# A change to a kernel

A Trainium2 kernel in raw Bass. Each change is traced through the code before it is run; then its result is given, and at the end why.

## The inputs

From the reference program:

~~~python
kernel_name = 'mk_sandwich_d1_jaxref_r2_9a5a61'
~~~

The reference program's inputs, by name, type and shape:

~~~text
L0_attn_x: float32 [2, 4096, 512]
L0_attn_w_qkv: float32 [1536, 512]
L0_attn_w_proj: float32 [512, 512]
L0_attn_b_proj: float32 [512]
L0_ffn_Wq: float32 [512, 512]
L0_ffn_Wk: float32 [512, 512]
L0_ffn_Wv: float32 [512, 512]
L0_ffn_Wqa: float32 [512, 64]
L0_ffn_Wqb: float32 [64, 512]
L0_ffn_Wka: float32 [512, 64]
L0_ffn_Wkb: float32 [64, 512]
L0_ffn_Wg1a: float32 [512, 16]
L0_ffn_Wg1b: float32 [16, 512]
L0_ffn_bg1: float32 [512]
L0_ffn_Wg2a: float32 [512, 16]
L0_ffn_Wg2b: float32 [16, 512]
L0_ffn_bg2: float32 [512]
L0_ffn_We: float32 [512, 4]
L0_ffn_Wga: float32 [512, 64]
L0_ffn_Wgb: float32 [64, 512]
L0_ffn_norm_w: float32 [64]
L0_ffn_Wo: float32 [512, 512]
~~~

## The kernel

This version passes the check below. Parts that the changes do not touch are left out, as marked.

~~~python
import concourse.bass as bass
from concourse import mybir
from contextlib import ExitStack
BATCH, SEQ, C = 2, 4096, 512
P = 128
KT = C // P
TILES = SEQ // P
GT = 4
GROUPS = TILES // GT
H1, D1 = 16, 32
H2, D2 = 8, 64
PAIRS = H2 // 2
NEXP = 4
REGION = 13060
PATHS = 1 + NEXP
LORA, GLR = 64, 16
# ... lines 17 to 21 left out
W_SCALE = 64.0
QZ_SCALE = 64.0
TINY = 1e-30
LS_SCALE = 16.0
# ... lines 26 to 37 left out
L_COLS = 2 * P + NEXP
def sandwich_kernel(nc, x_d, wqkv_d, wproj_d, bproj_d, wb_d, wl_d, ws_d, wo_d, nw_d, consts_d, out_d):
    f32, f16 = mybir.dt.float32, mybir.dt.float16
    ALU = mybir.AluOpType
    ACT = mybir.ActivationFunctionType
    X = mybir.AxisListType.X
# ... lines 44 to 49 left out
    with ExitStack() as ctx:
        def sb(name, *shape, dt=f32):
            return ctx.enter_context(nc.sbuf_tensor(name, [P, *shape], dt))
        wqk = sb("wqk", 2, KT, 2 * C, dt=f16)
        bproj = sb("bproj", C)
        wb = sb("wb", 2, KT, 3 * C, dt=f16)
        wl = sb("wl", 2, KT, L_COLS, dt=f16)
        ws = sb("ws", 2, 5, C, dt=f16)
        wo = sb("wo", 2, KT, C, dt=f16)
# ... lines 59 to 66 left out
        ident, causal, centred, halves = const("ident"), const("causal"), const("centred"), const("halves")
        blocks, score, one_rows = const("blocks"), const("score"), const("one_rows")
        mix = sb("mix", 2, KT, C, dt=f16)
        bias16 = sb("bias16", C, dt=f16)
        rk, ksum_q = sb("rk", KT), sb("ksum_q", KT)
        kden = sb("kden", KT, P)
        region = sb("region", REGION)
        region2 = sb("region2", REGION2)
        cursor = [0, 0]
        def cut(*shape, own=0, dt=f32):
            n = 1
            for k in shape:
                n *= k
            words = n // 2 if dt == f16 else n
            a = (region, region2)[own][:, cursor[own]:cursor[own] + words]
            cursor[own] += words
            if dt == f16:
                a = a.bitcast(f16)
            if len(shape) == 1:
                return a
            names = "abcd"[:len(shape)]
            return a.rearrange(f"p ({' '.join(names)}) -> p {' '.join(names)}", **dict(zip(names, shape)))
# ... lines 89 to 94 left out
        cursor[0] = 0
        moment = cut(KT, C)
        ctxT = cut(KT, P)
        cursor[0] = 2 * GT * C
        w_in = cut(KT, 2 * C)
        cursor[0] = 2 * GT * C
        mix_f = cut(KT, C)
        cursor[0] = 0
        qz, xn = cut(C), cut(2, C, dt=f16)
        xnT, qz16 = cut(2, KT, P, dt=f16), cut(2, KT, P, dt=f16)
# ... lines 105 to 107 left out
        ls16 = gch[:, 0:2 * C].bitcast(f16).rearrange("p (x a b) -> p x a b", x=2, a=2)
        v, vm = cut(2, C), cut(NEXP, C)
        ep1, em1, ep2, em2 = cut(C), cut(C), cut(C), cut(C)
        q1g, k1g, q2g, k2g = ep1, em1, ep2, em2
# ... lines 112 to 123 stand in the diff
        x4 = cut(GT, C, own=1)
        kacc = cut(2, C, own=1)
        assert cursor[1] <= REGION2, cursor
        cursor[1] = 0
# ... lines 128 to 130 left out
        cursor[1] = 0
# ... lines 132 to 134 left out
        decay = sb("decay", PAIRS, PATHS)
        exs = sb("exs", 2, PAIRS, PATHS, 2)
        og, og16, ogT = sb("og", C), sb("og16", 2, C, dt=f16), sb("ogT", 2, KT, P, dt=f16)
        osq = junk = og
# ... lines 139 to 145 stand in the diff
        xmean, wsum = sb("xmean", 1), sb("wsum", KT)
        lnv = sb("lnv", 3, 1)
        rstd = sb("rstd", 3, 1)
        lnv1, rstd1 = sb("lnv1", 1), sb("rstd1", 1)
# ... lines 150 to 156 stand in the diff
        bank = [psum[:, i, :] for i in range(8)]
        bank16 = [x.bitcast(f16) for x in bank]
        sems = {}
        def S(name):
            if name not in sems:
                sems[name] = ctx.enter_context(nc.semaphore(name))
            return sems[name]
        CREDITS = {
            "scalar": ["xT4_full", "kh_ok", "q_read", "xh_ok",
                       "xnT_ok", "low1_ok", "labi_ok", "lexp_ok", "abs_ok", "ex_ok", "ln_ok", "sig_ok",
# ... lines 167 to 178 stand in the diff
                S(name)
        def cur(n):
            return n + 2
        def prev(n):
            return n + 1
# ... lines 184 to 237 left out
        def _(pe):
            mm = nc.tensor.matmul
# ... lines 240 to 242 left out
            def mm3(out, lhs, rhs, start, stop):
# ... lines 244 to 261 stand in the diff
                if again:
# ... lines 263 to 268 left out
            def low_rank(n):
                pe.wait_ge(S("xnT_ok"), cur(n))
                for part in range(2):
                    for g in range(KT):
                        last = mm3(bank[7][:, part * P:(part + 1) * P], lambda x: wl[:, x, g, part * P:(part + 1) * P],
                            lambda x: xnT[:, x, g, :], g == 0, g == KT - 1)
                last.then_inc(S("low_pe"), 1)
# ... lines 276 to 288 stand in the diff
                mm(out, low[:, which, :], ws[:, 0, k, :], start=True, stop=False)
                return mm(out, low[:, which, :], ws[:, 1, k, :], start=False, stop=True)
            def gates(n):
                pe.wait_ge(S("low_ok"), cur(n))
                pe.wait_ge(S("am1_ok"), prev(n))
                pe.wait_ge(S("am2_ok"), prev(n))
                for k, which in ((0, 1), (1, 1), (2, 0)):
                    last = second(bank[4 + k], which, k)
                last.then_inc(S("g_pe"), 1)
            def wide(n, where, w0, done):
                for g in range(KT):
                    last = mm3(bank[where], lambda x: xnT[:, x, g, :], lambda x: wb[:, x, g, w0:w0 + C], g == 0, g == KT - 1)
                last.then_inc(S(done), 1)
# ... lines 302 to 329 stand in the diff
                    f = slice(pr * P, (pr + 1) * P)
                    for x in range(2):
                        mm(bank[1][:, pr * 10:pr * 10 + 2], ls16[:, x, 0, f], halves16[:, :], start=(x == 0), stop=(x == 1))
                    for x in range(2):
                        last = mm(bank[1][:, pr * 10 + 2:pr * 10 + 10], ls16[:, x, 1, f],
                                  hm[:, :, :].rearrange("p e h -> p (e h)"), start=(x == 0), stop=(x == 1))
# ... lines 336 to 348 stand in the diff
                    for odd in range(2):
                        h = slice(odd * D2, odd * D2 + D2)
                        last = mm(bank[where[odd]][:, pr * P:(pr + 1) * P], kT[h, pr, :], qT[h, pr, :], start=True, stop=True)
                last.then_inc(S("a_pe"), 1)
            def state_products(n, p, ahead):
                pe.wait_ge(S("vm_ok"), cur(n))
# ... lines 355 to 360 left out
                pe.wait_ge(S("e2_ok"), cur(n))
                if ahead:
                    pe.wait_ge(S("x1_ok"), cur(n + 1))
# ... lines 364 to 381 stand in the diff
                for pr in range(PAIRS):
                    for odd in range(2):
                        h = 2 * pr + odd
                        last = mm(bank[7][:, h * D2:(h + 1) * D2], am1[:, odd, pr, :], v[:, p, h * D2:(h + 1) * D2],
                                  start=False, stop=True, skip_group_check=True)
                last.then_inc(S("o_pe"), 1)
            def og_transpose(n):
                pe.wait_ge(S("og_ok"), cur(n))
# ... lines 390 to 399 left out
            def step(n, p, front=True, back=True, ahead=True):
                m, mp = n - 1, 1 - p
                if front:
                    low_rank(n)
# ... lines 404 to 425 stand in the diff
                    half_sums(n)
                if ahead:
# ... lines 428 to 436 left out
            with batches(pe) as b:
# ... lines 438 to 499 left out
                for g in range(KT):
# ... lines 501 to 507 stand in the diff
                step(n0, 0, back=False)
# ... lines 509 to 514 left out
        def _(act):
# ... lines 516 to 524 left out
            def rstd_of(n, k, src, eps):
                ac(junk[:, :], src, ACT.Square, accum_out=ss[:, k, :]).then_inc(S(f"ss{k}_ok"), 1)
                act.wait_ge(S(f"ss{k}_ok"), n + 1)
                ac(lnv[:, k, :], ss[:, k, :], ACT.Ln, bias=eps[:, :], scale=1.0 / C).then_inc(S(f"lnv{k}_ok"), 1)
                act.wait_ge(S(f"lnv{k}_ok"), n + 1)
                ac(rstd[:, k, :], lnv[:, k, :], ACT.Exp, scale=-0.5).then_inc(S(f"rstd{k}"), 1)
            def to_cols(n, dst, where, k, done):
                act.wait_ge(S("tr_pe"), n * 4 + 2 + k)
                ac(dst.rearrange("p a b -> p (a b)"), bank[where], ACT.Copy).then_inc(S(done), 1)
            def ahead_centre(n, p):
                act.wait_ge(S(f"xb{p}_in"), loads(n, p))
                ac(junk[:, :], xb[:, p, :], ACT.Copy, scale=1.0 / C, accum_out=xmean[:, :]).then_inc(S("xmean_ok"), 1)
                act.wait_ge(S("xmean_ok"), n + 1)
# ... lines 538 to 544 stand in the diff
                act.wait_ge(S("rstd1"), n + 1)
                act.wait_ge(S("t_pe"), prev(n))
                ac(xn[:, 0], x1[:, p, :], ACT.Copy, scale=rstd[:, 1, :]).then_inc(S("xnh_ok"), 1)
            def ahead_full(n, p):
                act.wait_ge(S("t_pe"), cur(n))
                act.wait_ge(S("q1_pe"), prev(n))
                ac(xnT.rearrange("p x a b -> p (x a b)"), bank16[7], ACT.Copy).then_inc(S("xnT_ok"), 1)
# ... lines 552 to 560 stand in the diff
                up, down = slice(0, LORA), slice(LORA, P)
# ... lines 562 to 564 left out
                ac(low[down, 3, :], parts[down, 1, :], ACT.Copy, scale=LOW_SCALE).then_inc(S("low1_ok"), 1)
            def front_label(n):
                act.wait_ge(S("lab_ok"), n + 1)
                act.wait_ge(S("rx_pe"), prev(n))
                ac(lab_i[:, :], ident16[:, :], ACT.Copy, scale=lab[:, :]).then_inc(S("labi_ok"), 1)
# ... lines 570 to 582 left out
            def front_sig_high(n):
                act.wait_ge(S("ls_ok"), cur(n))
                ac(ls16[:, 0].rearrange("p a b -> p (a b)"), logsig[:, 0:2, :].rearrange("p a b -> p (a b)"), ACT.Copy,
                   scale=LS_SCALE).then_inc(S("lsh_ok"), 1)
            def front_sig(n):
                ac(logsig[:, 2, :], logsig[:, 2, :], ACT.Exp).then_inc(S("sig_ok"), 1)
            def front_v(n, p):
                act.wait_ge(S("v_pe"), cur(n))
                ac(v[:, p, :], bank[1], ACT.Copy, scale=1.0 / W_SCALE).then_inc(S("v_ok"), 1)
            def front_ke(n):
                act.wait_ge(S("kd_ok"), cur(n))
                ac(kd, kd, ACT.Exp).then_inc(S("ke_ok"), 1)
            def front_exps(n):
                act.wait_ge(S("cum1_pe"), cur(n))
                act.wait_ge(S("tr_pe"), n * 4 + 1)
                act.wait_ge(S("u_pe"), prev(n))
# ... lines 599 to 606 stand in the diff
                ac(exs[:, p, :, :, :].rearrange("p a b c -> p (a b c)"), bank[1][:, 0:PAIRS * 10], ACT.Exp,
                   scale=1.0 / LS_SCALE).then_inc(S("exs_ok"), 1)
            def front_transposed(n):
# ... lines 610 to 624 stand in the diff
                act.wait_ge(S("oln_ok"), n + 1)
                ac(ors[:, :], oln[:, :], ACT.Exp, scale=-0.5).then_inc(S("ors_ok"), 1)
            def back_og(n):
                act.wait_ge(S("og_pe"), cur(n))
                act.wait_ge(S("wo_pe"), prev(n))
# ... lines 630 to 633 left out
            def step(n, p, front=True, back=True, ahead=True):
                m = n - 1
                if front:
                    front_low(n)
                    front_v(n, p)
                    front_label(n)
# ... lines 640 to 653 stand in the diff
                if back:
# ... lines 655 to 672 left out
            with batches(act) as b:
# ... lines 674 to 687 left out
                def query(g, m):
# ... lines 689 to 691 left out
                    ac(q4[:, :, m, :], bank[3].rearrange("p (t c) -> p t c", t=GT), ACT.Relu,
                       scale=1.0 / W_SCALE).then_inc(S("q_read"), 1)
# ... lines 694 to 738 left out
                n0 = b * TILES
# ... lines 740 to 755 left out
        def _(pool):
# ... lines 757 to 773 left out
            def row_sums(w, rows):
                half = C // 2
# ... lines 776 to 824 left out
            def add_keys(u):
# ... lines 826 to 839 stand in the diff
                nc.gpsimd.tensor_tensor(am1[:, :, :, :], am1[:, :, :, :], am2[:, :, :, :], ALU.add).then_inc(S("am_ok"), 1)
            def front_vm(n, p):
                pool.wait_ge(S("v_ok"), cur(n))
# ... lines 843 to 849 stand in the diff
                nc.gpsimd.tensor_tensor(kd.rearrange("p (h d) -> p h d", h=H2), kd.rearrange("p (h d) -> p h d", h=H2),
                                        kfac[:, :].unsqueeze(2).to_broadcast([P, H2, D2]), ALU.mult).then_inc(S("kr_ok"), 1)
                pool.wait_ge(S("e2_ok"), cur(n))
                pool.wait_ge(S("kr_ok"), cur(n))
                nc.gpsimd.tensor_tensor(k2g, kd, em2, ALU.mult).then_inc(S("k2g_ok"), 1)
            def front_state(n):
                pool.wait_ge(S("decay_ok"), n + 1)
# ... lines 857 to 872 stand in the diff
                    front_k2(n)
                    front_state(n)
            for b in range(BATCH):
# ... lines 876 to 891 left out
                n0 = b * TILES
# ... lines 893 to 899 left out
        def _(dve):
# ... lines 901 to 921 left out
            def heads(ap):
                return ap.rearrange("p (h d) -> p h d", h=H2)
            def wide(ap, n):
                return ap.unsqueeze(2).to_broadcast([ap.shape[0], ap.shape[1], n])
            def split(n, dst, src, high, done):
                ve.tensor_copy(dst[:, 0], src).then_inc(S(high), 1)
                dve.wait_ge(S(high), n + 1)
                ve.tensor_tensor(dst[:, 1], src, dst[:, 0], ALU.subtract).then_inc(S(done), 1)
            def ahead_residual(n, p, again=True):
                if again:
# ... lines 932 to 938 stand in the diff
            def back_masks(n):
# ... lines 940 to 946 stand in the diff
                dve.wait_ge(S("a_pe"), n * 2 + 3)
                dve.wait_ge(S("am_ok"), prev(n))
# ... lines 949 to 952 left out
            def back_carry1(n):
                dve.wait_ge(S("u_pe"), cur(n))
# ... lines 955 to 969 stand in the diff
                g, g_low, g_copy = slice(ROW_G, ROW_ONE), slice(0, 2 * GLR), slice(2 * GLR, 4 * GLR)
# ... lines 971 to 974 left out
                ve.tensor_scalar(low[g_copy, 1, :], parts[g, 0, :], LOW_SCALE, None, ALU.mult)
# ... lines 976 to 982 stand in the diff
                ve.tensor_scalar(ldiff[:, :], logits, lmax[:, :], None, ALU.subtract).then_inc(S("ldiff_ok"), 1)
# ... lines 984 to 996 stand in the diff
                dve.wait_ge(S("rr_ok"), n + 1)
                ve.tensor_scalar(rq[:, :], rr[:, :], D2 ** -0.5, None, ALU.mult).then_inc(S("rq_ok"), 1)
# ... lines 999 to 1011 stand in the diff
                dve.wait_ge(S("sil_ok"), prev(n))
                ve.scalar_tensor_tensor(flat(logsig), psum[:, 4:7, :].rearrange("p a b -> p (a b)"), 0.0, gch,
                                        ALU.min, ALU.subtract).then_inc(S("ls_ok"), 1)
            def front_sil(n, p):
                dve.wait_ge(S("sig_ok"), cur(n))
                ve.tensor_tensor(sil[:, p, :], bank[6], logsig[:, 2, :], ALU.mult).then_inc(S("sil_ok"), 1)
            def front_lslow(n):
                dve.wait_ge(S("lsh_ok"), n + 1)
                ve.scalar_tensor_tensor(flat(ls16[:, 1]), flat(logsig[:, 0:2, :]), LS_SCALE, flat(ls16[:, 0]),
# ... lines 1021 to 1032 stand in the diff
                dve.wait_ge(S("ksum_ok"), n + 1)
                ve.reciprocal(krec[:, :], ksum[:, :]).then_inc(S("krec_ok"), 1)
                dve.wait_ge(S("krec_ok"), n + 1)
                ve.tensor_scalar(kfac[:, :], krec[:, :], rr[:, :], None, ALU.mult).then_inc(S("kfac_ok"), 1)
            def front_gated_1(n):
# ... lines 1038 to 1044 stand in the diff
                dve.wait_ge(S("rq_ok"), n + 1)
                ve.scalar_tensor_tensor(q2g, bank[4], rq[:, :], ep2, ALU.mult, ALU.mult).then_inc(S("q2g_ok"), 1)
            def front_decay(n, p):
                dve.wait_ge(S("exs_ok"), cur(n))
                dve.wait_ge(S("state_ok"), prev(n))
                ve.tensor_tensor(decay[:, :, :], exs[:, 1 - p, :, :, 1], exs[:, p, :, :, 0], ALU.mult).then_inc(S("decay_ok"), 1)
            def ahead_qz(n, p):
# ... lines 1052 to 1058 stand in the diff
                dve.wait_ge(S("y_pe"), prev(n))
                split(n, qz16.rearrange("p x a b -> p x (a b)"), qz[:, :], "qzh_ok", "qz_ok")
            def back_norm(n):
                dve.wait_ge(S("osq_ok"), cur(n))
# ... lines 1063 to 1069 stand in the diff
            def back_split(n):
                dve.wait_ge(S("ogf_ok"), n + 1)
                dve.wait_ge(S("og_pe"), prev(n))
                split(n, og16[:, :, :], og[:, :], "ogh_ok", "og_ok")
            def back_out(n, p):
# ... lines 1075 to 1077 left out
                ve.scalar_tensor_tensor(ob[:, p, :], bank[7], rstd[:, 2, :], x1[:, p, :], ALU.mult, ALU.add).then_inc(S("out_ok"), 1)
            def step(n, p, front=True, back=True, ahead=True):
                m, mp = n - 1, 1 - p
# ... lines 1081 to 1087 left out
                    front_label(n)
# ... lines 1089 to 1103 stand in the diff
                    back_gated(m, mp)
# ... lines 1105 to 1121 left out
            with batches(dve) as b:
# ... lines 1123 to 1173 left out
                dve.wait_ge(S("ctx_pe"), b * 2 + 2)
# ... lines 1175 to 1182 stand in the diff
                n0 = b * TILES
                dve.wait_ge(S("mix_ok"), b * 2 + 1)
                ve.scalar_tensor_tensor(flat(mix[:, 1]), flat(mix_f), W_SCALE, flat(mix[:, 0]), ALU.mult, ALU.subtract).then_inc(S("mix_ok"), 1)
# ... lines 1186 to 1196 left out
def layouts(i):
    import numpy as np
    def tiles(w):
        return np.ascontiguousarray(w.reshape(w.shape[0] // P, P, w.shape[1]).transpose(1, 0, 2))
    a = {k: np.asarray(v) for k, v in i.items()}
    low = np.zeros((C, L_COLS), np.float32)
    low[:, 0:LORA] = a["L0_ffn_Wga"]
    low[:, ROW_G:ROW_G + GLR] = a["L0_ffn_Wg1a"]
    low[:, ROW_G + GLR:ROW_ONE] = a["L0_ffn_Wg2a"]
    low[:, P:P + LORA] = a["L0_ffn_Wqa"]
    low[:, P + LORA:2 * P] = a["L0_ffn_Wka"]
    low[:, 2 * P:] = a["L0_ffn_We"]
    second = np.zeros((P, 5, C), np.float32)
    for gate, (w, bias) in enumerate((("L0_ffn_Wg1b", "L0_ffn_bg1"), ("L0_ffn_Wg2b", "L0_ffn_bg2"))):
        for rows in range(0, ROW_ONE, 2 * GLR):
            second[rows + gate * GLR:rows + gate * GLR + GLR, gate] = a[w]
        second[ROW_ONE:ROW_ONE + 2, gate] = a[bias]
    for k, w in ((2, "L0_ffn_Wgb"), (3, "L0_ffn_Wqb"), (4, "L0_ffn_Wkb")):
        second[0:LORA, k] = second[LORA:, k] = a[w]
    cst = np.zeros((P, N_CONSTS), np.float32)
    s, t = np.arange(P)[:, None], np.arange(P)[None, :]
    def put(name, value):
        lo, hi = CONSTS[name]
# ... lines 1220 to 1230 left out
    return {
        "x": np.ascontiguousarray(a["L0_attn_x"].reshape(BATCH * SEQ, C)),
        "wqkv": tiles(a["L0_attn_w_qkv"].T),
        "wproj": tiles(a["L0_attn_w_proj"].T),
        "bproj": np.ascontiguousarray(np.broadcast_to(a["L0_attn_b_proj"][None], (P, C))),
        "wb": tiles(np.concatenate([a["L0_ffn_Wq"], a["L0_ffn_Wk"], a["L0_ffn_Wv"]], 1)),
        "wl": tiles(low),
        "ws": second,
        "wo": tiles(a["L0_ffn_Wo"]),
        "nw": np.ascontiguousarray(np.tile(a["L0_ffn_norm_w"], 2)[:, None]),
        "consts": cst,
    }
def kernel(**inputs):
    import numpy as np
# ... lines 1245 to 1253 left out
~~~

## The check

Each version is built for the chip and then run in the instruction-level simulator with its race detector on. The run must end, and the outputs must be finite and agree with the reference within bounds. A version can fail by a data race, a semaphore race, a deadlock, NaN or inf, wrong values, a read of memory that it has not written, or a refusal by the build. The simulator fills memory that was never written with NaN and refuses most reads of bytes that still belong to an earlier tile.

## Change 1, to the kernel above

~~~diff
--- before.py
+++ after.py
@@ -112,12 +112,13 @@
         kd = cut(C)
         q1T, k1T, q2T, k2T = cut(PAIRS, P), cut(PAIRS, P), cut(PAIRS, P), cut(PAIRS, P)
         assert cursor[0] <= REGION, cursor
-        qm = cut(NEXP, PAIRS, P, own=1)
         am1, am2 = cut(2, PAIRS, P, own=1), cut(2, PAIRS, P, own=1)
-        state = cut(PAIRS, PATHS, P, own=1)
-        carry = cut(PAIRS, PATHS, D2, own=1)
         sil, x1 = cut(2, C, own=1), cut(2, C, own=1)
-        loaded_at = cursor[1]
+        state0, statex = cut(PAIRS, P, own=1), cut(PAIRS, NEXP * D2, own=1)
+        carry0, carryx = cut(PAIRS, P, own=1), cut(PAIRS, NEXP * D2, own=1)
+        osum = cut(C, own=1)
+        loaded_at = max(cursor[1], KT * 3 * C + KT * L_COLS + 5 * C)
+        cursor[1] = loaded_at
         xb, qb, ob = cut(2, C, own=1), cut(2, KT, P, own=1), cut(2, C, own=1)
         assert cursor[1] <= REGION2, cursor
         cursor[1] = loaded_at
@@ -139,7 +140,6 @@
         same_c, same_d = sb("same_c", P), sb("same_d", P, dt=f16)
         ones16 = sb("ones16", P, dt=f16)
         centred16, halves16 = sb("centred16", P, dt=f16), sb("halves16", 2, dt=f16)
-        mb = sb("mb", NEXP, P)
         lab_i = sb("lab_i", P, dt=f16)
         eps_z, eps_y = sb("eps_z", 1), sb("eps_y", 1)
         ss = sb("ss", 3, 1)
@@ -150,7 +150,7 @@
         st1, mv1 = sb("st1", 6), sb("mv1", 2)
         ones = sb("ones", 1)
         lmax, ldiff, lexp, lsum, rr, rq = sb("lmax", 1), sb("ldiff", 4), sb("lexp", 4), sb("lsum", 1), sb("rr", 1), sb("rq", 1)
-        lscore, lab, m4, hm = sb("lscore", 4), sb("lab", 1), sb("m4", 4), sb("hm", NEXP, 2, dt=f16)
+        lscore, lab, m4, hm = sb("lscore", 4), sb("lab", 1), sb("m4", 2, 4), sb("hm", NEXP, 2, dt=f16)
         kmax, ksum, krec, kfac = sb("kmax", H2), sb("ksum", H2), sb("krec", H2), sb("kfac", H2)
         oms, oln, ors = sb("oms", H2), sb("oln", H2), sb("ors", H2)
         psum = ctx.enter_context(nc.psum_tensor("psum", [P, 8, 512], f32))
@@ -167,12 +167,12 @@
                        "v_ok", "ke_ok", "e1_ok", "e2_ok", "exs_ok", "q1T_ok", "k1T_ok", "q2T_ok", "k2T_ok",
                        "osq_ok", "ogT_ok", "z_ok", "xc_ok", "xnh_ok", "x1m_ok"],
             "vector": ["xn8_ok", "xf_ok", "kl_ok", "low_ok", "x1_ok", "xn_ok", "am1_ok", "am2_ok", "carry1_ok", "carry_ok", "ldiff_ok",
-                       "same_ok", "mb_ok", "ls_ok", "lsl_ok", "sil_ok", "kd_ok", "k1g_ok", "q1g_ok", "q2g_ok",
+                       "same_ok", "osum_ok", "ls_ok", "lsl_ok", "sil_ok", "kd_ok", "k1g_ok", "q1g_ok", "q2g_ok",
                        "qz_ok", "on_ok", "og_ok", "out_ok", "hm_ok"],
             "tensor": ["xT4_pe", "q_pe", "k_pe", "moment_pe", "y_pe", "tr_pe", "a_pe", "t_pe", "u_pe", "low_pe",
-                       "inter_pe", "rx_pe", "route_pe", "g_pe", "o_pe", "k2_pe", "q1_pe", "q2_pe", "cum1_pe", "cum_pe", "sum_pe",
+                       "ia_pe", "ib_pe", "inter_pe", "rx_pe", "route_pe", "g_pe", "o_pe", "k2_pe", "q1_pe", "q2_pe", "cum1_pe", "cum_pe", "sum_pe",
                        "den_pe", "og_pe", "wo_pe", "v_pe"],
-            "gpsimd": ["kacc_ok", "qm_ok", "am_ok", "vm_ok", "kr_ok", "k2g_ok", "state_ok"],
+            "gpsimd": ["kacc_ok", "am_ok", "vm_ok", "kr_ok", "k2g_ok", "state_ok"],
         }
         for names in CREDITS.values():
             for name in names:
@@ -244,18 +244,20 @@
                 mm(out, lhs(0), rhs(0), start=start, stop=False)
                 mm(out, lhs(0), rhs(1), start=False, stop=False)
                 return mm(out, lhs(1), rhs(0), start=False, stop=stop)
-            def den(n, p, ahead=True):
+            def den(n, p, ahead=True, back=True):
                 pe.wait_ge(S(f"qb{p}_in"), loads(n, p))
+                if back:
+                    pe.wait_ge(S("sel_ok"), (n - 2) * 8 + 8)
                 if ahead:
                     pe.wait_ge(S("carry_ok"), n)
                 for g in range(KT):
-                    last = mm(bank[3][:, g * P:(g + 1) * P], kden[:, g, :], qb[:, p, g, :], start=True, stop=True)
+                    last = mm(bank[0][:, g * P:(g + 1) * P], kden[:, g, :], qb[:, p, g, :], start=True, stop=True)
                 last.then_inc(S("den_pe"), 1)
             def y_mm(n):
                 pe.wait_ge(S("qz_ok"), cur(n))
-                mm(bank[3], ones16[:, :], bias16[:, :], start=True, stop=False)
+                mm(bank[0], ones16[:, :], bias16[:, :], start=True, stop=False)
                 for g in range(KT):
-                    last = mm3(bank[3], lambda x: qz16[:, x, g, :], lambda x: mix[:, x, g, :], False, g == KT - 1)
+                    last = mm3(bank[0], lambda x: qz16[:, x, g, :], lambda x: mix[:, x, g, :], False, g == KT - 1)
                 last.then_inc(S("y_pe"), 1)
             def xn_transpose(n, again=True):
                 pe.wait_ge(S("xn_ok"), cur(n))
@@ -276,13 +278,13 @@
             def route(n):
                 pe.wait_ge(S("am1_ok"), prev(n))
                 for g in range(KT):
-                    last = mm3(bank[0][:, P:P + NEXP], lambda x: xnT[:, x, g, :], lambda x: wl[:, x, g, 2 * P:],
+                    last = mm3(bank[2][:, 0:NEXP], lambda x: xnT[:, x, g, :], lambda x: wl[:, x, g, 2 * P:],
                                g == 0, g == KT - 1)
                 last.then_inc(S("route_pe"), 1)
             def label_bc(n):
                 pe.wait_ge(S("labi_ok"), cur(n))
-                pe.wait_ge(S("ldiff_ok"), cur(n))
-                mm(bank[0][:, 0:P], ones16[:, :], lab_i[:, :], start=True, stop=True).then_inc(S("rx_pe"), 1)
+                pe.wait_ge(S("low_ok"), cur(n))
+                mm(bank[7][:, 2 * P:3 * P], ones16[:, :], lab_i[:, :], start=True, stop=True).then_inc(S("rx_pe"), 1)
             def second(out, which, k):
                 if which == 1:
                     return mm(out, low[:, 1, :], ws[:, 0, k, :], start=True, stop=True)
@@ -302,28 +304,35 @@
             def project_v(n):
                 pe.wait_ge(S("carry1_ok"), prev(n))
                 wide(n, 1, 2 * C, "v_pe")
-            def project_k2(n):
-                pe.wait_ge(S("v_ok"), cur(n))
-                second(bank[1], 3, 4).then_inc(S("k2_pe"), 1)
-            def project_k(n):
-                pe.wait_ge(S("mb_ok"), cur(n))
+            def project_k2(n, back):
+                pe.wait_ge(S("carry_ok"), prev(n))
+                if back:
+                    pe.wait_ge(S("sel_ok"), (n - 1) * 8 + 4)
+                second(bank[3], 3, 4).then_inc(S("k2_pe"), 1)
+            def project_k(n, back):
+                pe.wait_ge(S("ldiff_ok"), cur(n))
+                if back:
+                    pe.wait_ge(S("sel_ok"), (n - 1) * 8 + 4)
                 for g in range(KT):
-                    mm3(bank[0], lambda x: xnT[:, x, g, :], lambda x: wb[:, x, g, C:2 * C], g == 0, g == KT - 1)
+                    mm3(bank[2], lambda x: xnT[:, x, g, :], lambda x: wb[:, x, g, C:2 * C], g == 0, g == KT - 1)
             def project_q2(n):
                 pe.wait_ge(S("ls_ok"), cur(n))
                 second(bank[4], 2, 3).then_inc(S("q2_pe"), 1)
             def project_q1(n):
                 pe.wait_ge(S("ls_ok"), cur(n))
                 wide(n, 5, 0, "q1_pe")
-            def cumulate(n):
+            def cumulate(n, back):
+                pe.wait_ge(S("v_ok"), cur(n))
+                if back:
+                    pe.wait_ge(S("sel_ok"), (n - 1) * 8 + 8)
                 pe.wait_ge(S("lsl_ok"), cur(n))
                 pe.wait_ge(S("same_ok"), cur(n))
                 pe.wait_ge(S("hm_ok"), cur(n))
                 pe.wait_ge(S("kd_ok"), cur(n))
                 pe.wait_ge(S("carry_ok"), prev(n))
                 for gate, weights, done in ((0, centred16[:, :], "cum1_pe"), (1, same_d[:, :], "cum_pe")):
-                    mm(bank[1 + gate], weights, ls16[:, 0, gate, :], start=True, stop=False)
-                    mm(bank[1 + gate], weights, ls16[:, 1, gate, :], start=False, stop=True).then_inc(S(done), 1)
+                    mm(bank[1 + 2 * gate], weights, ls16[:, 0, gate, :], start=True, stop=False)
+                    mm(bank[1 + 2 * gate], weights, ls16[:, 1, gate, :], start=False, stop=True).then_inc(S(done), 1)
             def half_sums(n):
                 pe.wait_ge(S("e1_ok"), cur(n))
                 for pr in range(PAIRS):
@@ -336,13 +345,13 @@
                 last.then_inc(S("sum_pe"), 1)
             def transposes(n):
                 pe.wait_ge(S("sil_ok"), cur(n))
-                for src, where, ready in ((q1g, 5, "q1g_ok"), (k1g, 0, "k1g_ok"), (q2g, 4, "q2g_ok"), (k2g, 6, "k2g_ok")):
+                for src, where, ready in ((q1g, 5, "q1g_ok"), (k1g, 2, "k1g_ok"), (q2g, 4, "q2g_ok"), (k2g, 6, "k2g_ok")):
                     pe.wait_ge(S(ready), cur(n))
                     for g in range(PAIRS):
                         last = nc.tensor.transpose(bank[where][:, g * P:(g + 1) * P], src[:, g * P:(g + 1) * P], ident)
                     last.then_inc(S("tr_pe"), 1)
             def scores(n, path):
-                kT, qT, where, k_ready, q_ready = ((k1T, q1T, (0, 5), "k1T_ok", "q1T_ok"), (k2T, q2T, (4, 6), "k2T_ok", "q2T_ok"))[path]
+                kT, qT, where, k_ready, q_ready = ((k1T, q1T, (2, 5), "k1T_ok", "q1T_ok"), (k2T, q2T, (4, 6), "k2T_ok", "q2T_ok"))[path]
                 pe.wait_ge(S(q_ready), cur(n))
                 pe.wait_ge(S(k_ready), cur(n))
                 for pr in range(PAIRS):
@@ -364,18 +373,31 @@
                 for pr in range(PAIRS):
                     for odd in range(2):
                         h = 2 * pr + odd
-                        last = mm(psum[odd * D2:odd * D2 + D2, 2 + pr // 2, (pr % 2) * 256:(pr % 2) * 256 + 256],
+                        last = mm(psum[odd * D2:odd * D2 + D2, 3 * (pr // 2), (pr % 2) * 256:(pr % 2) * 256 + 256],
                                   k2g[:, h * D2:(h + 1) * D2], vm[:, :, h * D2:(h + 1) * D2], start=True, stop=True)
                 last.then_inc(S("u_pe"), 1)
-            def inter(n):
+            def inter(n, front):
+                pe.wait_ge(S("state_ok"), cur(n))
+                pe.wait_ge(S("q2T_ok"), cur(n))
+                pe.wait_ge(S("am1_ok"), cur(n))
+                pe.wait_ge(S("carry_ok"), cur(n))
+                if front:
+                    pe.wait_ge(S("ldiff_ok"), cur(n + 1))
+                for half, done in ((0, "ia_pe"), (1, "ib_pe")):
+                    if half and front:
+                        pe.wait_ge(S("v_ok"), cur(n + 1))
+                    for head in (0, 3, 2, 1):
+                        pr, odd = 2 * half + head // 2, head % 2
+                        h = slice(odd * D2, odd * D2 + D2)
+                        last = mm(psum[:, 2 - 2 * half + head // 2, odd * 256:odd * 256 + 256], q2T[h, pr, :], statex[h, pr, :],
+                                  start=True, stop=True)
+                    last.then_inc(S(done), 1)
                 pe.wait_ge(S("out_ok"), prev(n))
-                pe.wait_ge(S("state_ok"), cur(n))
-                pe.wait_ge(S("qm_ok"), cur(n))
+                if front:
+                    pe.wait_ge(S("same_ok"), cur(n + 1))
                 for pr in range(PAIRS):
-                    for path in range(PATHS):
-                        q = q1T[:, pr, :] if path == 0 else qm[:, path - 1, pr, :]
-                        last = mm(bank[7][:, pr * P:(pr + 1) * P], q, state[:, pr, path, :],
-                                  start=(pr == 0 and path == 0), stop=False, skip_group_check=True)
+                    last = mm(bank[7][:, pr * P:(pr + 1) * P], q1T[:, pr, :], state0[:, pr, :],
+                              start=(pr == 0), stop=False, skip_group_check=True)
                 last.then_inc(S("inter_pe"), 1)
             def intra(n, p):
                 pe.wait_ge(S("am_ok"), cur(n))
@@ -404,22 +426,22 @@
                     route(n)
                     project_v(n)
                     gates(n)
-                    project_k2(n)
                     label_bc(n)
                 if back:
-                    inter(m)
+                    inter(m, front)
                     intra(m, mp)
                 if front:
-                    project_k(n)
+                    project_k2(n, back)
+                    project_k(n, back)
                 if ahead:
-                    den(n + 1, mp)
+                    den(n + 1, mp, back=back)
                 if front:
                     project_q1(n)
                 if back:
                     og_transpose(m)
                 if front:
                     project_q2(n)
-                    cumulate(n)
+                    cumulate(n, back)
                 if back:
                     out_mm(m)
                 if front:
@@ -501,7 +523,7 @@
                     mm(bank[(1, 2, 3, 4)[g]], ctxT[:, g, :], wproj[:, g, :], start=True, stop=True).then_inc(S("mix_pe"), 1)
                 pe.wait_ge(S("mix_f_ok"), b + 1)
                 n0 = b * TILES
-                den(n0, 0, ahead=False)
+                den(n0, 0, ahead=False, back=False)
                 pe.wait_ge(S("mix_ok"), b * 2 + 2)
                 y_mm(n0)
                 xn_transpose(n0, again=False)
@@ -538,7 +560,7 @@
                 ac(xb[:, p, :], xb[:, p, :], ACT.Identity, bias=xmean[:, :], scale=-1.0).then_inc(S("xc_ok"), 1)
             def ahead_norm1(n):
                 act.wait_ge(S("y_pe"), cur(n))
-                rstd_of(n, 0, bank[3], eps_y)
+                rstd_of(n, 0, bank[0], eps_y)
             def ahead_norm2(n, p):
                 act.wait_ge(S("x1_ok"), cur(n))
                 rstd_of(n, 1, x1[:, p, :], zero_eps)
@@ -552,9 +574,9 @@
                 ac(x1[:, p, :], x1[:, p, :], ACT.Identity, bias=xmean[:, :]).then_inc(S("x1m_ok"), 1)
             def ahead_z(n):
                 act.wait_ge(S("den_pe"), cur(n))
-                ac(bank[3], bank[3], ACT.Ln, bias=eps_z[:, :]).then_inc(S("zln_ok"), 1)
+                ac(bank[0], bank[0], ACT.Ln, bias=eps_z[:, :]).then_inc(S("zln_ok"), 1)
                 act.wait_ge(S("zln_ok"), n + 1)
-                ac(bank[3], bank[3], ACT.Exp, scale=-1.0).then_inc(S("z_ok"), 1)
+                ac(bank[0], bank[0], ACT.Exp, scale=-1.0).then_inc(S("z_ok"), 1)
             def front_low(n):
                 act.wait_ge(S("low_pe"), cur(n))
                 act.wait_ge(S("q2_pe"), prev(n))
@@ -599,8 +621,8 @@
                 ac(ep1, bank[1], ACT.Exp, scale=1.0 / LS_SCALE)
                 ac(em1, bank[1], ACT.Exp, scale=-1.0 / LS_SCALE).then_inc(S("e1_ok"), 1)
                 act.wait_ge(S("cum_pe"), cur(n))
-                ac(ep2, bank[2], ACT.Exp, scale=1.0 / LS_SCALE)
-                ac(em2, bank[2], ACT.Exp, scale=-1.0 / LS_SCALE).then_inc(S("e2_ok"), 1)
+                ac(ep2, bank[3], ACT.Exp, scale=1.0 / LS_SCALE)
+                ac(em2, bank[3], ACT.Exp, scale=-1.0 / LS_SCALE).then_inc(S("e2_ok"), 1)
             def front_exs(n, p):
                 act.wait_ge(S("sum_pe"), cur(n))
                 act.wait_ge(S("state_ok"), prev(n))
@@ -610,15 +632,14 @@
                 act.wait_ge(S("inter_pe"), prev(n))
                 act.wait_ge(S("a_pe"), n * 2 + 1)
                 to_cols(n, q1T, 5, 0, "q1T_ok")
-                to_cols(n, k1T, 0, 1, "k1T_ok")
+                to_cols(n, k1T, 2, 1, "k1T_ok")
             def front_transposed2(n):
-                act.wait_ge(S("qm_ok"), prev(n))
                 to_cols(n, q2T, 4, 2, "q2T_ok")
                 to_cols(n, k2T, 6, 3, "k2T_ok")
             def back_square(n):
-                act.wait_ge(S("o_pe"), cur(n))
+                act.wait_ge(S("osum_ok"), cur(n))
                 act.wait_ge(S("og_ok"), prev(n))
-                ac(osq[:, :], bank[7], ACT.Square).then_inc(S("osq_ok"), 1)
+                ac(osq[:, :], osum, ACT.Square).then_inc(S("osq_ok"), 1)
             def back_rms(n):
                 act.wait_ge(S("oms_ok"), n + 2)
                 ac(oln[:, :], oms[:, :], ACT.Ln, bias=zero_eps[:, :], scale=1.0 / D2).then_inc(S("oln_ok"), 1)
@@ -640,14 +661,12 @@
                     front_gates(n, 0)
                     front_router(n)
                     front_gates(n, 1)
+                    front_sig_high(n)
+                if back:
+                    back_square(m)
+                    back_rms(m)
+                if front:
                     front_ke(n)
-                if back:
-                    back_square(m)
-                if front:
-                    front_sig_high(n)
-                if back:
-                    back_rms(m)
-                if front:
                     front_sig(n)
                 if ahead:
                     ahead_z(n + 1)
@@ -826,14 +845,6 @@
                 pool.wait_ge(S("kl_ok"), cur(u))
                 pool.wait_ge(S("kacc_ok"), prev(u))
                 nc.gpsimd.tensor_tensor(kacc, kacc, k16, ALU.add).then_inc(S("kacc_ok"), 1)
-            def back_qm(n):
-                pool.wait_ge(S("q2T_ok"), cur(n))
-                pool.wait_ge(S("mb_ok"), cur(n))
-                pool.wait_ge(S("state_ok"), cur(n))
-                pool.wait_ge(S("inter_pe"), prev(n))
-                for e in range(NEXP):
-                    last = nc.gpsimd.tensor_tensor(qm[:, e, :, :], q2T, mb[:, e, :].unsqueeze(1).to_broadcast([P, PAIRS, P]), ALU.mult)
-                last.then_inc(S("qm_ok"), 1)
             def back_am(n):
                 pool.wait_ge(S("am2_ok"), cur(n))
                 pool.wait_ge(S("am1_ok"), cur(n))
@@ -843,7 +854,7 @@
                 pool.wait_ge(S("hm_ok"), cur(n))
                 wait_alone(pool, S("u_pe"), prev(n))
                 for e in range(NEXP):
-                    last = nc.gpsimd.tensor_scalar(vm[:, e, :], v[:, p, :], m4[:, e:e + 1], 1.0, ALU.mult, ALU.mult)
+                    last = nc.gpsimd.tensor_scalar(vm[:, e, :], v[:, p, :], m4[:, p, e:e + 1], 1.0, ALU.mult, ALU.mult)
                 last.then_inc(S("vm_ok"), 1)
             def front_k2(n):
                 pool.wait_ge(S("kfac_ok"), n + 1)
@@ -857,16 +868,12 @@
                 pool.wait_ge(S("inter_pe"), prev(n))
                 pool.wait_ge(S("carry_ok"), prev(n))
                 pool.wait_ge(S("vm_ok"), cur(n))
-                for odd, done in ((0, "state_half"), (1, "state_ok")):
-                    h = slice(odd * D2, odd * D2 + D2)
-                    if odd:
-                        pool.wait_ge(S("state_half"), n + 1)
-                    nc.gpsimd.tensor_tensor(state[h, :, :, h], carry[h, :, :, :],
-                                            decay[h, :, :].unsqueeze(3).to_broadcast([D2, PAIRS, PATHS, D2]),
-                                            ALU.mult).then_inc(S(done), 1)
+                nc.gpsimd.tensor_tensor(state0, carry0, decay[:, :, 0].unsqueeze(2).to_broadcast([P, PAIRS, P]), ALU.mult)
+                nc.gpsimd.tensor_tensor(statex.rearrange("p a (e d) -> p a e d", e=NEXP), carryx.rearrange("p a (e d) -> p a e d", e=NEXP),
+                                        decay[:, :, 1:PATHS].unsqueeze(3).to_broadcast([P, PAIRS, NEXP, D2]),
+                                        ALU.mult).then_inc(S("state_ok"), 1)
             def step(n, p, front=True, back=True):
                 if back:
-                    back_qm(n - 1)
                     back_am(n - 1)
                 if front:
                     front_vm(n, p)
@@ -932,7 +939,7 @@
                     dve.wait_ge(S("out_ok"), n)
                 dve.wait_ge(S("rstd0"), n + 1)
                 dve.wait_ge(S("xc_ok"), cur(n))
-                ve.scalar_tensor_tensor(x1[:, p, :], bank[3], rstd[:, 0, :], xb[:, p, :], ALU.mult, ALU.subtract).then_inc(S("x1_ok"), 1)
+                ve.scalar_tensor_tensor(x1[:, p, :], bank[0], rstd[:, 0, :], xb[:, p, :], ALU.mult, ALU.subtract).then_inc(S("x1_ok"), 1)
             def ahead_low(n, p):
                 dve.wait_ge(S("xnh_ok"), cur(n))
                 ve.scalar_tensor_tensor(xn[:, 1], x1[:, p, :], rstd[:, 1, :], xn[:, 0], ALU.mult, ALU.subtract).then_inc(S("xn_ok"), 1)
@@ -940,7 +947,7 @@
                 dve.wait_ge(S("a_pe"), n * 2 + 2)
                 dve.wait_ge(S("o_pe"), prev(n))
                 for odd in range(2):
-                    last = ve.tensor_tensor(am1[:, odd, :, :], bank[(0, 5)[odd]].rearrange("p (a b) -> p a b", a=PAIRS),
+                    last = ve.tensor_tensor(am1[:, odd, :, :], bank[(2, 5)[odd]].rearrange("p (a b) -> p a b", a=PAIRS),
                                             causal.unsqueeze(1).to_broadcast([P, PAIRS, P]), ALU.mult)
                 last.then_inc(S("am1_ok"), 1)
             def back_masks2(n):
@@ -955,15 +962,32 @@
                 dve.wait_ge(S("state_ok"), cur(n))
                 for odd in range(2):
                     h = slice(odd * D2, odd * D2 + D2)
-                    last = ve.tensor_tensor(carry[h, :, 0, :], bank[1][h, 0:PAIRS * D2].rearrange("p (a b) -> p a b", a=PAIRS),
-                                            state[h, :, 0, h], ALU.add)
+                    last = ve.tensor_tensor(carry0[h, :, h], bank[1][h, 0:PAIRS * D2].rearrange("p (a b) -> p a b", a=PAIRS),
+                                            state0[h, :, h], ALU.add)
                 last.then_inc(S("carry1_ok"), 1)
             def back_carry(n):
-                for odd in range(2):
-                    h = slice(odd * D2, odd * D2 + D2)
-                    last = ve.tensor_tensor(carry[h, :, 1:PATHS, :], psum[h, 2:4, :].rearrange("p a (r e d) -> p (a r) e d", r=2, e=NEXP),
-                                            state[h, :, 1:PATHS, h], ALU.add)
+                for half in range(2):
+                    last = ve.tensor_tensor(carryx[:, 2 * half:2 * half + 2, :], bank[3 * half].rearrange("p (r c) -> p r c", r=2),
+                                            statex[:, 2 * half:2 * half + 2, :], ALU.add)
                 last.then_inc(S("carry_ok"), 1)
+            def back_select(n, p):
+                dve.wait_ge(S("osq_ok"), prev(n))
+                dve.wait_ge(S("on_ok"), prev(n))
+                for half in range(2):
+                    dve.wait_ge(S(("ia_pe", "ib_pe")[half]), cur(n))
+                    to = osum[:, half * 256:half * 256 + 256].rearrange("p (h d) -> p h d", h=H2 // 2)
+                    of = psum[:, 2 - 2 * half:4 - 2 * half, :].rearrange("p b (r e d) -> p (b r) e d", r=2, e=NEXP)
+                    for e in range(NEXP):
+                        if e == 0:
+                            step_ = ve.tensor_scalar(to, of[:, :, e, :], m4[:, p, e:e + 1], None, ALU.mult)
+                        else:
+                            dve.wait_ge(S("sel_ok"), n * 8 + half * 4 + e)
+                            step_ = ve.scalar_tensor_tensor(to, of[:, :, e, :], m4[:, p, e:e + 1], to, ALU.mult, ALU.add)
+                        step_.then_inc(S("sel_ok"), 1)
+            def back_join(n):
+                dve.wait_ge(S("o_pe"), cur(n))
+                dve.wait_ge(S("sel_ok"), n * 8 + 8)
+                ve.tensor_tensor(osum, bank[7], osum, ALU.add).then_inc(S("osum_ok"), 1)
             def front_low(n):
                 dve.wait_ge(S("low1_ok"), cur(n))
                 up, down = slice(0, LORA), slice(LORA, P)
@@ -976,7 +1000,7 @@
                 ve.scalar_tensor_tensor(low[up, 3, :], parts[down, 1, :], LOW_SCALE, low[down, 3, :], *minus).then_inc(S("low_ok"), 1)
             def front_router(n):
                 dve.wait_ge(S("route_pe"), cur(n))
-                logits = bank[0][:, P:P + NEXP]
+                logits = bank[2][:, 0:NEXP]
                 ve.reduce_max(lmax[:, :], logits, X).then_inc(S("lmax_ok"), 1)
                 dve.wait_ge(S("lmax_ok"), n + 1)
                 ve.scalar_tensor_tensor(lscore[:, :], logits, lmax[:, :], score, ALU.is_equal, ALU.mult).then_inc(S("lscore_ok"), 1)
@@ -984,13 +1008,13 @@
             def front_label(n):
                 dve.wait_ge(S("lscore_ok"), n + 1)
                 ve.reduce_max(lab[:, :], lscore[:, :], X).then_inc(S("lab_ok"), 1)
-            def front_onehot(n):
+            def front_onehot(n, p):
                 dve.wait_ge(S("lab_ok"), n + 1)
                 dve.wait_ge(S("vm_ok"), prev(n))
-                ve.tensor_scalar(m4[:, :], score, lab[:, :], None, ALU.is_equal).then_inc(S("m4_ok"), 1)
+                ve.tensor_scalar(m4[:, p, :], score, lab[:, :], None, ALU.is_equal).then_inc(S("m4_ok"), 1)
                 dve.wait_ge(S("m4_ok"), n + 1)
                 dve.wait_ge(S("sum_pe"), prev(n))
-                ve.tensor_tensor(hm[:, :, :], wide(m4[:, :], 2), halves.unsqueeze(1).to_broadcast([P, NEXP, 2]), ALU.mult).then_inc(S("hm_ok"), 1)
+                ve.tensor_tensor(hm[:, :, :], wide(m4[:, p, :], 2), halves.unsqueeze(1).to_broadcast([P, NEXP, 2]), ALU.mult).then_inc(S("hm_ok"), 1)
             def front_prob(n):
                 dve.wait_ge(S("lexp_ok"), cur(n))
                 ve.reciprocal(rr[:, :], lsum[:, :]).then_inc(S("rr_ok"), 1)
@@ -999,13 +1023,9 @@
             def front_masks(n):
                 dve.wait_ge(S("rx_pe"), cur(n))
                 dve.wait_ge(S("cum_pe"), prev(n))
-                row = bank[0][:, 0:P]
+                row = bank[7][:, 2 * P:3 * P]
                 ve.scalar_tensor_tensor(same_d[:, :], row, lab[:, :], centred, ALU.is_equal, ALU.mult)
                 ve.scalar_tensor_tensor(same_c[:, :], row, lab[:, :], causal, ALU.is_equal, ALU.mult).then_inc(S("same_ok"), 1)
-                dve.wait_ge(S("qm_ok"), prev(n))
-                for e in range(NEXP):
-                    last = ve.tensor_scalar(mb[:, e, :], row, float(NEXP - e), None, ALU.is_equal)
-                last.then_inc(S("mb_ok"), 1)
             def front_logsig(n):
                 dve.wait_ge(S("ln_ok"), cur(n))
                 dve.wait_ge(S("sum_pe"), prev(n))
@@ -1021,12 +1041,12 @@
                                         ALU.mult, ALU.subtract).then_inc(S("lsl_ok"), 1)
             def front_kmax(n):
                 dve.wait_ge(S("k2_pe"), cur(n))
-                ve.reduce_max(kmax[:, :], heads(bank[1]), X).then_inc(S("kmax_ok"), 1)
+                ve.reduce_max(kmax[:, :], heads(bank[3]), X).then_inc(S("kmax_ok"), 1)
             def front_kdiff(n):
                 dve.wait_ge(S("kmax_ok"), n + 1)
                 dve.wait_ge(S("kr_ok"), prev(n))
                 dve.wait_ge(S("k2g_ok"), prev(n))
-                ve.tensor_tensor(heads(kd), heads(bank[1]), wide(kmax[:, :], D2), ALU.subtract).then_inc(S("kd_ok"), 1)
+                ve.tensor_tensor(heads(kd), heads(bank[3]), wide(kmax[:, :], D2), ALU.subtract).then_inc(S("kd_ok"), 1)
             def front_kfac(n):
                 dve.wait_ge(S("ke_ok"), cur(n))
                 ve.reduce_sum(ksum[:, :], heads(kd), X).then_inc(S("ksum_ok"), 1)
@@ -1038,7 +1058,7 @@
                 dve.wait_ge(S("e1_ok"), cur(n))
                 dve.wait_ge(S("q1_pe"), cur(n))
                 ve.scalar_tensor_tensor(q1g, bank[5], D2 ** -0.5 / W_SCALE, ep1, ALU.mult, ALU.mult).then_inc(S("q1g_ok"), 1)
-                ve.scalar_tensor_tensor(k1g, bank[0], 1.0 / W_SCALE, em1, ALU.mult, ALU.mult).then_inc(S("k1g_ok"), 1)
+                ve.scalar_tensor_tensor(k1g, bank[2], 1.0 / W_SCALE, em1, ALU.mult, ALU.mult).then_inc(S("k1g_ok"), 1)
             def front_gated_q2(n):
                 dve.wait_ge(S("e2_ok"), cur(n))
                 dve.wait_ge(S("q2_pe"), cur(n))
@@ -1052,7 +1072,7 @@
                 dve.wait_ge(S("z_ok"), cur(n))
                 for g in range(KT):
                     last = ve.scalar_tensor_tensor(qz[:, g * P:(g + 1) * P], qb[:, p, g, :], ksum_q[:, g:g + 1],
-                                                   bank[3][:, g * P:(g + 1) * P], ALU.mult, ALU.mult)
+                                                   bank[0][:, g * P:(g + 1) * P], ALU.mult, ALU.mult)
                 last.then_inc(S("qzf_ok"), 1)
             def ahead_qz_split(n):
                 dve.wait_ge(S("qzf_ok"), n + 1)
@@ -1063,7 +1083,7 @@
                 ve.reduce_sum(oms[:, :], heads(osq[:, :]), X).then_inc(S("oms_ok"), 1)
             def back_normed(n, p):
                 dve.wait_ge(S("ors_ok"), n + 1)
-                ve.tensor_tensor(heads(og[:, :]), heads(bank[7]), wide(ors[:, :], D2), ALU.mult).then_inc(S("on_ok"), 1)
+                ve.tensor_tensor(heads(og[:, :]), heads(osum), wide(ors[:, :], D2), ALU.mult).then_inc(S("on_ok"), 1)
             def back_gated(n, p):
                 dve.wait_ge(S("on_ok"), cur(n))
                 ve.tensor_tensor(og[:, :], og[:, :], sil[:, p, :], ALU.mult).then_inc(S("ogf_ok"), 1)
@@ -1089,15 +1109,21 @@
                 if back:
                     back_carry(m)
                 if front:
-                    front_onehot(n)
+                    front_onehot(n, p)
                     front_masks(n)
-                    front_kmax(n)
-                    front_kdiff(n)
+                if back:
+                    back_select(m, mp)
+                if front:
                     front_prob(n)
                     front_logsig(n)
                 if back:
+                    back_join(m)
+                if front:
+                    front_kmax(n)
+                if back:
                     back_norm(m)
                 if front:
+                    front_kdiff(n)
                     front_lslow(n)
                 if back:
                     back_normed(m, mp)
@@ -1175,8 +1201,8 @@
                 ve.scalar_tensor_tensor(ctxT, bank[0].rearrange("p (g m) -> p g m", g=KT), 1.0 / W_SCALE,
                                         blocks.unsqueeze(1).to_broadcast([P, KT, P]), ALU.mult, ALU.mult).then_inc(S("ctx_ok"), 1)
                 dve.wait_ge(S("late_split"), 1)
-                ve.memset(state, 0.0)
-                ve.memset(carry, 0.0).then_inc(S("carry_zero"), 1)
+                ve.memset(carry0, 0.0)
+                ve.memset(carryx, 0.0).then_inc(S("carry_zero"), 1)
                 dve.wait_ge(S("carry_zero"), b + 1)
                 dve.wait_ge(S("mix_f_ok"), b + 1)
                 ve.tensor_scalar(flat(mix[:, 0]), flat(mix_f), W_SCALE, None, ALU.mult).then_inc(S("mix_ok"), 1)
~~~

### Trace

1. Hunks in order.
 - Region2 cuts: `qm`, `state`, `carry` go; `state0`, `statex`, `carry0`, `carryx`, `osum` come; `loaded_at` gets a floor.
 - `mb` goes; `m4` becomes [2,4].
 - Credits: `mb_ok`, `qm_ok` go; `osum_ok`, `ia_pe`, `ib_pe` come. `sel_ok` is new and uncredited.
 - PE: den/y move to bank 0, routing and k to bank 2, label to bank 7 columns 256:384, k2 to bank 3, second cumulation to bank 3, state products to banks 0 and 3. `inter` is rewritten over banks 2,3, then 0,1, then 7.
 - ACT: bank numbers, `back_square` from `osum`, a reordered step.
 - Pool: `back_qm` goes, the state update becomes two ops.
 - DVE: carries, `back_select`, `back_join`, m4 parity, order, memsets of `carry0`/`carryx`.

2. Space in words. am1+am2 2048, sil+x1 2048, state0 512, statex 1024, carry0 512, carryx 1024, osum 512: cursor 7680. The floor is 4*1536 + 4*260 + 2560 = 9744, so `loaded_at` = 9744, plus 3072 gives 12816. The old sum was 9984 + 3072 = 13056, which passed the same assert. The floor equals fp32 copies of `wb`, `wl` and `ws`. The raw cuts are left out. The DVE waits `late_split` before its memsets. Closed as far as printed.

3. Is anything in `state0` read unwritten now that its memset is gone? Pool writes all of `state0` from all of `carry0`, and all of `statex` from `carryx`. Both carries are fully memset. Pool waits `decay_ok >= n+1`, raised by the DVE after the memsets and their `carry_zero` wait. `carry0[h, :, h]` writes diagonal blocks only, so off-diagonal blocks stay zero and the full 128-row q1T product is right. Both Pool operands are SBUF; shapes [P,4,128] and [P,4,4,64] match. The two ops share no output, so dropping `state_half` leaves no dependency.

4. State reuse: `front_state(n)` waits `inter_pe` prev and `carry_ok` prev, covering PE and DVE reads of n-1. `inter_pe` sits on the last bank-7 matmul, after all statex matmuls; the Trainium skill (TensorE page) says matmuls complete in program order. Closed.

5. Does ACT overwrite q2T too early without `qm_ok`? `front_transposed(n)` still waits `inter_pe` prev and `a_pe >= 2n+1`, one credit plus both score groups of n-1. Those cover every remaining q2T reader. Closed.

6. Bank 2. Scores(m) are read by `back_masks`; `route(n)` waits `am1_ok` prev(n) = cur(m). The router read raises `ldiff_ok`; `inter` waits cur(n) of it plus `am1_ok`. `project_k` waits `sel_ok >= (n-1)*8+4`, the first half of m. k is read into k1g; the transpose waits `k1g_ok`; scores wait `k1T_ok`. Closed.

7. Bank 3. u(m) is read by `back_carry`; inter waits `carry_ok` cur(m). k2 waits the same carry and selection count 4. kmax and kdiff read, `kd_ok` gates cumulation, `e2_ok` gates the state products. Closed.

8. Bank 0. u(m) is read by carry, then the second half of inter, then `den(n+1)` waits `((n+1)-2)*8+8` = m*8+8 and `carry_ok >= n+1` = cur(m). z, qz and y follow; `y_mm` waits `qz_ok`. The state products wait `x1_ok` cur(n+1), which follows ACT's norm read through `rstd0`. For n0, `back=False`: the prologue's bank-0 read precedes the `mix_f_ok` and `mix_ok` values waited for. With `ahead=False` on a front step, cumulation already waited for m*8+8. Closed.

9. Bank 1. `project_v` is read by `front_v`; inter's second half waits `v_ok` cur(n). Cumulation waits `v_ok` and m*8+8. With no front, `carry_ok` cur(m) follows the carry1 read on the DVE. Closed.

10. Bank 7. The low-rank output is read by ACT then DVE; `label_bc` waits `low_ok`. The label is read only in `front_masks`, which raises `same_ok`; inter waits cur(n) before its pr=0 start=True matmul. That start clears the bank's bits, so pr 1..3 overwrite and `intra` accumulates. `back_join` waits `o_pe` and is now bank 7's only reader of o; out waits on `og`, which follows. Closed.

11. `sel_ok` by hand. n=0: half 0 gives 1,2,3,4 with waits 1,2,3; half 1 gives 5..8 with waits 5,6,7; join waits 8. n=1 starts at 8, waits 9,10,11, then 13,14,15. n=63 ends at 512. Only the DVE increments it, and each accumulating read of `to` is after the previous completion. No ambiguous wait.

12. Indexing: half 0 uses banks 2,3 with pr 0,1; half 1 banks 0,1 with pr 2,3. The view (b r) gives head 2*(pr%2)+odd, and `to` starts at half*256. m4 expert e matches vm expert e, hence carryx block e. m4 parity: onehot(n) writes p, select(m) reads 1-p; select(n-2) finished a step earlier. `osum` reuse waits `osq_ok` and `on_ok` prev. One PSUM input per selection op, the other in SBUF: legal.

13. Deadlock? DVE step n: router, carry, onehot, masks, select(m), prob, logsig, join, kmax, norm, kdiff, lslow, normed. Select needs ia/ib, which need ldiff(n) and v(n), both earlier. The bank-7 part needs `same_ok`, raised before select. Join needs intra, fed by Pool `back_am`. ACT runs sig_high (needs `ls_ok`, before join), square (`osum_ok`), rms (norm), ke (`kd_ok`). kmax needs k2, issued after intra and needing selection count 4 only. `og_transpose` follows den. No cycle is visible; the hidden tails keep their positions.

14. Row tiles in `inter`: heads 0,3,2,1 give (bank A, rows 0-63), (B, 64-127), (B, 0-63), (A, 64-127). Head 3 and head 2 are adjacent, in one bank and from different row tiles. The PSUM page of the Trainium skill says such writes can collide when in flight together. Head 2 shares rows with head 0, so it can start about when head 0 ends, while head 3 may be finishing. The columns differ and both are on one queue whose matmuls start and complete in order, so no bytes conflict. Whether the check counts this as a bank conflict is not settled by the lines; it stays open as a chip hazard.

15. Weighing: every relocated bank, the zero blocks, selection counts and m4 parity close. The riskiest new access is the pair in step 14, closed for data by in-order matmuls and disjoint columns, but open as a bank conflict. Next is bank 0's den write, closed by `pe.wait_ge(S("sel_ok"), (n - 2) * 8 + 8)`. The forecast is a pass, with a bank conflict as the main alternative.

Verdict before the run: it passes the check (chance of passing: 73 in 100).

### Result

The version failed with a data race.

~~~text
PsumBankConflict: PSUM bank conflict (core 0): PE WRITE(psum) and the earlier PE WRITE(psum) both use PSUM bank 3, partitions 0-31, and nothing orders them: the earlier instruction is PE instruction #1690 and engine PE is only synchronized with PE instructions through #1683. PSUM collision: two Tensor Engine matmuls from different row tiles (stationary operands at SBUF partitions 64 and 0, tiling mode 64x128) write the same PSUM bank quadrant (partitions 0-127 and 0-127) without ordering. The PE array runs different row tiles of one tiling mode concurrently; on trn2 this is NRT error 1004 (PSUM_COLLISION) at 4 or more fp32 columns per matmul and silently wrong sums at 1-2 columns.
Prior Instruction I-1599 :  PE Matmult out=[dt.float32@psum_set+1792:[[4096, 128], [1, 256]]] in=[dt.float32@region2_set+840448:[[13056, 64], [1, 256]], dt.float32@region_set+848000:[[13060, 64], [1, 128]]] start_tensor_calc=True stop_tensor_calc=True tile_size=(64, 128) tile_position=(64, 0) 
Current Instruction I-1600 :  PE Matmult out=[dt.float32@psum_set+1536:[[4096, 128], [1, 256]]] in=[dt.float32@region2_set+4864:[[13056, 64], [1, 256]], dt.float32@region_set+12160:[[13060, 64], [1, 128]]] start_tensor_calc=True stop_tensor_calc=True tile_size=(64, 128) tile_position=(0, 0) 
~~~

## Trying a fix

Step 14 found it. Instruction I-1599 is head 3 (offset 1792, rows 64-127) and I-1600 is head 2 (offset 1536, rows 0-63), both in bank 3 with no wait between. Heads 0 and 1 share bank 2 likewise. One completion wait after head 3 serves both pairs, in each half.

~~~diff
--- before.py
+++ after.py
@@ -388,4 +388,7 @@
                         pe.wait_ge(S("v_ok"), cur(n + 1))
                     for head in (0, 3, 2, 1):
+                        if head == 2:
+                            last.then_inc(S("ih_pe"), 1)
+                            pe.wait_ge(S("ih_pe"), n * 2 + half + 1)
                         pr, odd = 2 * half + head // 2, head % 2
                         h = slice(odd * D2, odd * D2 + D2)
~~~

Heads 0 and 3 use different banks. The increment on head 3 completes after head 0 as well, so heads 2 and 1 start with both banks quiet. The next half uses the other two banks. The new semaphore ih_pe gains two per tile, so n * 2 + half + 1 names each value once if inter runs once per tile from 0, as the selection counts also assume. The main risk is a fault later in the run, especially at the hidden batch boundary. Chance of passing: 77 in 100.

The patched version passed the check.

The pass confirms that completing head 3 before head 2 removes the conflict; the patched version was not run on a chip. It cures the fault in both halves and keeps the change whole. No run tested one half alone. The feared fault at the batch boundary did not appear. No other printed place needs mending: `scores` keeps each row tile in its own bank.

## Why change 1 failed

The rule is in the message and on the PSUM page of the Trainium skill: different row tiles must not write one bank quadrant at the same time, disjoint columns included. Before the change, `inter` multiplied `qm` and `state` over all 128 rows, so it had no row tiles to keep apart. A chip would be harmed: each matmul writes 256 columns, and both sources give error 1004 at 4 or more.

The trace in hindsight. Step 14 found the exact pair, then set it aside: "so no bytes conflict" and "Whether the check counts this as a bank conflict is not settled". It took in-order matmuls and disjoint columns as enough for the data. The PSUM page guards by bank and quadrant, not by address, and matmuls that start and end in order can still overlap in between. The printed lines have no wait between the two `mm` calls, and that settles the forecast. `scores` showed a safe shape: `bank[where[odd]]` gives each row half its own bank.

Step 15 repeats the slip where it calls the pair "closed for data by in-order matmuls and disjoint columns". Step 4's use of program order for `inter_pe` holds, since it concerns completion only. The patched version uses that same order: one increment on head 3 also covers head 0. The trace named no second fault, and the run showed none.

To carry over. When a change adds or moves matmuls that contract over only part of the 128 rows, list each one's row tile, bank and output quadrants. Two matmuls from different row tiles of one tiling mode that write one bank quadrant, next to each other in the code or not, can collide unless a wait or an explicit drain puts the later one after the earlier one's completion. Disjoint columns and in-order matmuls do not replace that wait.
